# A change to a kernel

A Trainium2 kernel in raw Bass. Each change is traced through the code before it is run; then its result is given, and at the end why.

## The kernel

This version passes the check below. Parts that the changes do not touch are left out, as marked.

~~~python
from contextlib import ExitStack
import concourse.bass as bass
from concourse import mybir
ALU = mybir.AluOpType
ACT = mybir.ActivationFunctionType
AX = mybir.AxisListType
F32 = mybir.dt.float32
F32R = mybir.dt.float32r
I32 = mybir.dt.int32
P = 128
TILE = 512
SUB = TILE // P
LAG = 4
WIDE = 4096.0
EPS = 1e-5
ZERO_POINT = 128.0
def macaron_kernel(nc, x, wa, ba, wb, bb, wc, bc, wd, bd, wy, by, gamma, beta,
                   q1, s1, b1, q2, s2, b2, out):
    B, S, D = x.shape
    N = wa.shape[1]
    F = q1.shape[1]
    NT = B * S // TILE
    KC = D // P
    FC = F // P
    PAIRS = (NT - 4) // 2
    HALF = FC // 2
    SUMS = HALF + 1
    assert KC == 2 and 2 * N == P and S == 2 * TILE and FC == 8 and NT % 2 == 0
    assert s1.shape[0] == KC and s2.shape[0] == FC
    x_view = x.rearrange("b s d -> (b s) d").rearrange("(t a p) d -> p t a d", p=P, a=SUB)
    out_view = out.rearrange("b s d -> (b s) d").rearrange("(t a p) d -> p t a d", p=P, a=SUB)
    R_S1, R_B1 = 0, KC * FC
    R_S2 = R_B1 + FC
    R_B2 = R_S2 + FC * KC
    R_GAMMA = R_B2 + KC
    R_BETA = R_GAMMA + KC
    R_AB = R_BETA + KC
    R_C = R_AB + 1
    ROWS = R_C + 1
    with ExitStack() as ctx:
        def sb(name, shape, dt=F32):
            return ctx.enter_context(nc.sbuf_tensor(name, shape, dt))
        def sem(name):
            return ctx.enter_context(nc.semaphore(name))
        resid = sb("resid", [P, NT, SUB, D])
        q1_int = sb("q1_int", [P, KC, F], I32)
        q2_int = sb("q2_int", [P, FC, D], I32)
        q1_sb = sb("q1_sb", [P, KC, F], F32R)
        q1_low = sb("q1_low", [P, KC, F], F32R)
        q2_sb = sb("q2_sb", [P, HALF, KC, P], F32R)
        q2_low = sb("q2_low", [P, HALF, KC, P], F32R)
        w2_hi = sb("w2_hi", [P, HALF, KC, P], F32R)
        w2_lo = sb("w2_lo", [P, HALF, KC, P], F32R)
# ... lines 54 to 63 stand in the diff
        minus_half = sb("minus_half", [P, 2 * SUB])
        stats = sb("stats", [P, SUB, 6])
        mean_var = sb("mean_var", [P, SUB, 2])
        var_terms = sb("var_terms", [P, 2 * SUB])
        rstd = sb("rstd", [P, 2 * SUB])
        res_scale = sb("res_scale", [P, SUB])
        res_shift = sb("res_shift", [P, SUB])
        wait_holder = sb("wait_holder", [P, 1])
        xhat = sb("xhat", [P, SUB, D])
        h_full = sb("h_full", [P, KC, TILE])
        h_hi = sb("h_hi", [P, 2, KC, TILE], F32R)
        h_lo = sb("h_lo", [P, 2, KC, TILE], F32R)
        u_sb = sb("u_sb", [P, 2, TILE])
        y_sb = sb("y_sb", [P, 4, TILE])
        g_full = sb("g_full", [P, 2, TILE])
        g_hi = sb("g_hi", [P, 4, TILE], F32R)
        g_lo = sb("g_lo", [P, 4, TILE], F32R)
        z_acc = sb("z_acc", [P, 2, KC, TILE])
        assert HALF * D == KC * TILE
        s2_wide = z_acc[:, 0, :, :].rearrange("p k (j n d) -> p (k j) n d", n=KC, d=P)
        w2_full = z_acc[:, 1, :, :].rearrange("p k (j n d) -> p (k j) n d", n=KC, d=P)
        q2_groups = q2_int[:, :, :].rearrange("p g (n d) -> p g n d", n=KC)
# ... lines 86 to 100 stand in the diff
        rows_loaded = sem("rows_loaded")
        q1_loaded = sem("q1_loaded")
        q2_loaded = sem("q2_loaded")
        mixer_loaded = sem("mixer_loaded")
        ident_zero = sem("ident_zero")
        consts_ready = sem("consts_ready")
# ... lines 107 to 113 left out
        w2_hi_ready = sem("w2_hi_ready")
        w2_ready = sem("w2_ready")
        largest_found = sem("largest_found")
        largest_turned = sem("largest_turned")
# ... lines 118 to 123 stand in the diff
        aggr_done = sem("aggr_done")
        var_ready = sem("var_ready")
        rstd_ready = sem("rstd_ready")
        res_terms = sem("res_terms")
        xhat_ready = sem("xhat_ready")
        resid_scaled = sem("resid_scaled")
        turned = sem("turned")
        turned_out = sem("turned_out")
        h_ready = sem("h_ready")
        fc1_done = sem("fc1_done")
        u_ready = sem("u_ready")
        y_ready = sem("y_ready")
# ... lines 136 to 138 left out
        z_added = [sem(f"z{n}_added") for n in range(KC)]
        back_done = sem("back_done")
        ffn_added = sem("ffn_added")
        ab_done = sem("ab_done")
# ... lines 143 to 152 stand in the diff
            return cols[:, r:r + 1]
        def wait(eng, signal, count):
            if type(count) is not int or count > 0:
                eng.wait_ge(signal, count)
# ... lines 157 to 160 left out
        def over_tiles(eng, tile):
            tile(0, 0, 0, 2)
            tile(1, 1, 1, 2)
            with eng.Fori(0, PAIRS) as i:
                tile(2 * i + 2, 0, 2, 2)
                tile(2 * i + 3, 1, 2, 2)
            tile(NT - 2, 0, 2, 1)
            tile(NT - 1, 1, 2, 0)
        block = ctx.enter_context(nc.Block())
        @block.sync
        def _(sp):
            sp.wait_ge(rows_zero, 1)
            small = [(s1.rearrange("k (c p) -> (k c) p", p=P), R_S1, KC * FC),
                     (b1.rearrange("(c p) -> c p", p=P), R_B1, FC),
                     (s2.rearrange("g (n p) -> (g n) p", p=P), R_S2, FC * KC),
                     (b2.rearrange("(n p) -> n p", p=P), R_B2, KC),
                     (gamma.rearrange("(k p) -> k p", p=P), R_GAMMA, KC),
                     (beta.rearrange("(k p) -> k p", p=P), R_BETA, KC)]
# ... lines 179 to 195 stand in the diff
            sp.wait_ge(stored, 16 * NT)
        @block.gpsimd
        def _(pool):
            nc.gpsimd.memset(rows[:, :], 0.0).then_inc(rows_zero, 1)
            nc.gpsimd.memset(ident[:, :], 0.0).then_inc(ident_zero, 1)
            pool.wait_ge(ident_zero, 1)
# ... lines 202 to 211 stand in the diff
                                        ALU.pow).then_inc(rstd_ready, 1)
            def h_low(ln, ff, par, c):
                pool.wait_ge(turned_out, 2 * ln + (c + 1))
                wait(pool, fc1_done, FC * ff - FC)
                nc.gpsimd.tensor_tensor(h_lo[:, par, c, :], h_full[:, c, :], h_hi[:, par, c, :].bitcast(F32),
                                        ALU.subtract).then_inc(h_ready, 1)
            def g_low(step, slot):
                pool.wait_ge(g_hi_ready, step + 1)
# ... lines 220 to 225 stand in the diff
                    for f in range(FC):
                        if before or f >= 1:
# ... lines 228 to 266 stand in the diff
            for n in range(KC):
                nc.scalar.activation(q2_sb[:, :, n, :], q2_groups[:, (1 - n) * HALF:(2 - n) * HALF, n, :],
                                     ACT.Copy, bias=-ZERO_POINT).then_inc(q2_ready, 1)
                nc.scalar.activation(w2_full[:, :, n, :], q2_groups[:, n * HALF:(n + 1) * HALF, n, :],
                                     ACT.Copy, bias=-ZERO_POINT).then_inc(w2_int_ready, 1)
# ... lines 272 to 286 stand in the diff
                wait(act, y_ready, step - 1)
                nc.scalar.activation(u_sb[:, f % 2, :], ps_fc1[:, f % 2, 0, :], ACT.Identity,
                                     bias=col(R_B1 + f), scale=col(R_S1 + f)).then_inc(u_ready, 1)
            def silu(step, slot):
                act.wait_ge(y_ready, step + 1)
                wait(act, g_ready, step - 1)
                nc.scalar.activation(g_full[:, slot % 2, :], y_sb[:, slot % 4, :], ACT.Silu)
# ... lines 294 to 299 stand in the diff
                    for f in range(FC):
                        first_group(FC * ff + f, f)
                        if before or f >= 1:
# ... lines 303 to 332 stand in the diff
        def _(dve):
            def statistics(t, blocks=range(SUB)):
                for a in blocks:
                    last = nc.vector.bn_stats(stats[:, a, :], resid[:, t, a, :])
                if blocks[-1] == SUB - 1:
                    last.then_inc(stats_done, 1)
            def variance(ln, twice):
                dve.wait_ge(stats_done, ln + 1)
                nc.vector.memset(wait_holder[:, :], 0.0)
                for a in range(SUB):
                    last = nc.vector.bn_aggr(mean_var[:, a, :], stats[:, a, :])
                last.then_inc(aggr_done, 1)
                dve.wait_ge(aggr_done, ln + 1)
                last = nc.vector.tensor_scalar(var_terms[:, 0:SUB], mean_var[:, :, 1], EPS, None, ALU.add)
                if twice:
                    last = nc.vector.tensor_scalar(var_terms[:, SUB:2 * SUB], mean_var[:, :, 1], 1.0 + EPS,
                                                   EPS * EPS, ALU.mult, ALU.add)
                last.then_inc(var_ready, 1)
            def normalise(ln, t, twice, blocks=range(SUB)):
                if blocks[0] == 0:
                    dve.wait_ge(rstd_ready, ln + 1)
                    wait(dve, turned, 2 * ln)
                at = SUB if twice else 0
                for a in blocks:
                    last = nc.vector.tensor_scalar(xhat[:, a, :], resid[:, t, a, :], mean_var[:, a, 0:1],
                                                   rstd[:, at + a:at + a + 1], ALU.subtract, ALU.mult)
                if blocks[-1] == SUB - 1:
                    last.then_inc(xhat_ready, 1)
            def residual(ff, t, blocks=range(SUB)):
                if blocks[0] == 0:
                    nc.vector.tensor_scalar(res_scale[:, :], rstd[:, 0:SUB], 0.5, 1.0, ALU.mult, ALU.add)
                    nc.vector.scalar_tensor_tensor(out=res_shift[:, :], in0=mean_var[:, :, 0], scalar=-0.5,
                                                   in1=rstd[:, 0:SUB], op0=ALU.mult,
                                                   op1=ALU.mult).then_inc(res_terms, 1)
                    dve.wait_ge(res_terms, ff + 1)
                for a in blocks:
                    last = nc.vector.tensor_scalar(resid[:, t, a, :], resid[:, t, a, :], res_scale[:, a:a + 1],
                                                   res_shift[:, a:a + 1], ALU.mult, ALU.add)
                if blocks[-1] == SUB - 1:
                    last.then_inc(resid_scaled, 1)
            def second_group(step, f):
                dve.wait_ge(u_ready, step + 1)
                wait(dve, g_hi_ready, step - 3)
                nc.vector.scalar_tensor_tensor(out=y_sb[:, f % 4, :], in0=ps_fc1[:, f % 2, 1, :],
                                               scalar=col(R_S1 + FC + f), in1=u_sb[:, f % 2, :],
                                               op0=ALU.mult, op1=ALU.add).then_inc(y_ready, 1)
            def add_group(step, ff, g, par):
                for n in range(KC):
# ... lines 381 to 383 left out
                    z, bank, scale = z_acc[:, par, n, :], ps_z[:, n, :], col(R_S2 + KC * g + n)
                    if added_before(g, n) == 0:
                        wait(dve, back_done, 2 * ff - 2)
                    else:
                        dve.wait_ge(z_added[n], SUMS * ff + added_before(g, n))
                    if in_sum(g, n) and n == 0:
                        op = nc.vector.tensor_scalar(z, bank, col(R_B2 + n), None, ALU.add)
                    elif in_sum(g, n):
                        op = nc.vector.tensor_tensor(z, bank, z, ALU.add)
                    elif g == 0:
                        op = nc.vector.tensor_scalar(z, bank, scale, col(R_B2 + n), ALU.mult, ALU.add)
                    else:
                        op = nc.vector.scalar_tensor_tensor(out=z, in0=bank, scalar=scale, in1=z,
                                                            op0=ALU.mult, op1=ALU.add)
                    op.then_inc(z_added[n], 1)
            def add_ffn(ff, t, half):
                dve.wait_ge(back_done, 2 * ff + (half + 1))
                dve.wait_ge(resid_scaled, ff + 1)
                part = resid[:, t, 2 * half:2 * half + 2, :]
                nc.vector.scalar_tensor_tensor(out=part, in0=ps_back[:, :].rearrange("p (a d) -> p a d", a=2),
                                               scalar=0.25, in1=part, op0=ALU.mult,
                                               op1=ALU.add).then_inc(ffn_added, 1)
            def feed_forward(ff0, ln0):
                def tile(t, par, before, behind):
                    ff, ln = t + ff0, t + ln0
                    for f in range(FC):
                        second_group(FC * ff + f, f)
                        if before or f >= LAG:
                            g = (f - LAG) % FC
                            if f >= LAG:
# ... lines 414 to 453 stand in the diff
                                        op=ALU.max, apply_absolute_value=True)
                dve.wait_ge(q2_ready, KC)
                nc.vector.tensor_reduce(out=largest[:, 1:2], in_=q2_sb[:, :, :, :].bitcast(F32), axis=AX.XYZ,
# ... lines 457 to 461 left out
                nc.vector.tensor_reduce(out=largest[0:1, 3:4], in_=ps_z[0:1, 0, 0:P], axis=AX.X,
                                        op=ALU.max).then_inc(largest_found, 1)
                dve.wait_ge(largest_found, 3)
                nc.vector.tensor_scalar(wide_flag[:, :], largest[0:1, 3:4], WIDE, None,
# ... lines 466 to 474 stand in the diff
                with dve.If(wide > 0):
                    chunks = [(q1_low[:, k, :], q1_sb[:, k, :], q1_int[:, k, :]) for k in range(KC)]
                    chunks += [(q2_low[:, :, n, :], q2_sb[:, :, n, :],
                                q2_groups[:, (1 - n) * HALF:(2 - n) * HALF, n, :]) for n in range(KC)]
                    for i, (low, high, whole) in enumerate(chunks):
                        nc.vector.tensor_scalar(whole.bitcast(F32), whole, -ZERO_POINT, None,
                                                ALU.add).then_inc(wide_full, 1)
                        dve.wait_ge(wide_full, i + 1)
                        nc.vector.tensor_tensor(low, whole.bitcast(F32), high.bitcast(F32),
                                                ALU.subtract).then_inc(wide_ready, 1)
            feed_forward(0, 0)
            def scan(t, par):
                dve.wait_ge(b_ready, t + 1)
                nc.vector.scalar_tensor_tensor(out=drive[:, par, :], in0=a_sb[:, par, :], scalar=1.0,
                                               in1=b_sb[:, par, :], op0=ALU.subtract,
                                               op1=ALU.mult).then_inc(drive_ready, 1)
                dve.wait_ge(drive_ready, t + 1)
# ... lines 492 to 531 stand in the diff
                for i, (w, v) in enumerate(pairs):
                    last = nc.tensor.matmul(out, w, v, start=start and i == 0, stop=stop and i == len(pairs) - 1)
                return last
            def fc1(step, ff, f, par):
                if f == 0:
                    pe.wait_ge(h_ready, 2 * ff + 2)
                wait(pe, y_ready, step - 1)
                for k in range(KC):
                    last = products(ps_fc1[:, f % 2, k, :],
                                    [(w[:, k, f * P:(f + 1) * P], h[:, par, k, :])
                                     for w in q1_parts for h in (h_hi, h_lo)])
                last.then_inc(fc1_done, 1)
            def fc2(step, ff, g):
                pe.wait_ge(g_ready, step + 1)
                for n in range(KC):
                    first = not in_sum(g, n) or g % HALF == 0
                    if first:
                        wait(pe, z_added[n], SUMS * ff + added_before(g, n))
                    parts = (w2_hi, w2_lo) if in_sum(g, n) else q2_parts
                    products(ps_z[:, n, :], [(w[:, g % HALF, n, :], v[:, g % 4, :])
                                             for w in parts for v in (g_hi, g_lo)],
                             start=first, stop=not in_sum(g, n) or g % HALF == HALF - 1).then_inc(fc2_done, 1)
            def turn_back(ff, par, half):
                for n in range(KC):
                    pe.wait_ge(z_added[n], SUMS * ff + SUMS)
                wait(pe, ffn_added, 2 * ff + half)
                for a in range(2):
                    at = (2 * half + a) * P
                    for n in range(KC):
                        last = nc.tensor.transpose(ps_back[:, a * D + n * P:a * D + (n + 1) * P],
                                                   z_acc[:, par, n, at:at + P], ident[:, :])
                last.then_inc(back_done, 1)
            def feed_forward(ff0, ln0):
                def tile(t, par, before, behind):
                    ff, ln = t + ff0, t + ln0
                    for f in range(FC):
# ... lines 568 to 622 stand in the diff
            pe.wait_ge(largest_found, 2)
            nc.tensor.transpose(ps_z[0:1, 0, 0:P], largest[:, 2:3], ident[:, :]).then_inc(largest_turned, 1)
            pe.wait_ge(cols_ready, 1)
# ... lines 626 to 655 left out
~~~

## The check

Each version is built for the chip and then run in the instruction-level simulator with its race detector on. The run must end, and the outputs must be finite and agree with the reference within bounds. A version can fail by a data race, a semaphore race, a deadlock, NaN or inf, wrong values, a read of memory that it has not written, or a refusal by the build. The simulator fills memory that was never written with NaN and refuses most reads of bytes that still belong to an earlier tile.

## Change 1, to the kernel above

~~~diff
--- before.py
+++ after.py
@@ -54,10 +54,12 @@
         largest = sb("largest", [P, 4])
         wide_flag = sb("wide_flag", [1, 1], I32)
         wab_sb = sb("wab_sb", [P, KC, 2 * N])
-        wc_sb = sb("wc_sb", [P, KC, N])
         wd_sb = sb("wd_sb", [P, KC, D])
-        wy_sb = sb("wy_sb", [N + 1, D])
-        bias_rows = sb("bias_rows", [N + 1, 2, D])
+        wc_parts = sb("wc_parts", [P, KC, 2, N], F32R)
+        wy_hi = sb("wy_hi", [P, D], F32R)
+        wy_lo = sb("wy_lo", [P, D], F32R)
+        bias_parts = sb("bias_parts", [N, 2, D], F32R)
+        ones = sb("ones", [N, P], F32R)
         rows = sb("rows", [ROWS, P])
         cols = sb("cols", [P, ROWS])
         ident = sb("ident", [P, P])
@@ -86,15 +88,22 @@
         assert FC * D == 2 * KC * TILE
         xn = q2_int[:, :, :].bitcast(F32).rearrange("p g d -> p (g d)")\
             .rearrange("p (b k n) -> p b k n", b=2, k=KC)
+        xn_hi, xn_lo = h_hi, h_lo
         a_sb, b_sb, c_sb = u_sb[0:N, :, :], y_sb[0:N, 0:2, :], g_full[0:N, :, :]
-        drive, state = h_full[0:N, :, :], z_acc[0:N, 0, :, :]
-        cs_sb = sb("cs_sb", [N + 1, 2, TILE])
+        drive, state = y_sb[0:N, 2:4, :], z_acc[0:N, 0, :, :]
+        scratch = q1_int[:, :, :].bitcast(F32).rearrange("p k f -> p (k f)").rearrange("p (b n) -> p b n", n=TILE)
+        c_part, c_sum, cs_full = (scratch[0:N, i, :] for i in range(3))
+        cs_parts = sb("cs_parts", [P, 2, TILE], F32R)
+        raw = resid[:, NT - 1, :, :].rearrange("p a d -> p (a d)")
+        bias_raw = raw[0:N, 0:2 * D].rearrange("p (b d) -> p b d", b=2)
+        wy_raw = raw[:, 2 * D:3 * D]
+        wc_raw = raw[:, 3 * D:3 * D + KC * N].rearrange("p (k n) -> p k n", k=KC)
         ps_fc1 = ctx.enter_context(nc.psum_tensor("ps_fc1", [P, 2, KC, TILE], F32))
         ps_z = ctx.enter_context(nc.psum_tensor("ps_z", [P, KC, TILE], F32))
         ps_tr = ctx.enter_context(nc.psum_tensor("ps_tr", [P, TILE], F32))
         ps_back = ctx.enter_context(nc.psum_tensor("ps_back", [P, TILE], F32))
         ps_ab = ps_z[:, 0, :]
-        ps_c = ps_z[0:N, 1, :]
+        ps_c = ps_z[:, 1, :]
         ps_mix = ps_fc1
         x_loaded = [sem("x_loaded_even"), sem("x_loaded_odd")]
         rows_zero = sem("rows_zero")
@@ -118,6 +127,8 @@
         flag_ready = sem("flag_ready")
         wide_full = sem("wide_full")
         wide_ready = sem("wide_ready")
+        raw_zero = sem("raw_zero")
+        mixer_rounded = sem("mixer_rounded")
         mixer_ready = sem("mixer_ready")
         stored = sem("stored")
         stats_done = sem("stats_done")
@@ -143,10 +154,15 @@
         c_done = sem("c_done")
         a_ready = sem("a_ready")
         b_ready = sem("b_ready")
+        c_part_ready = sem("c_part_ready")
+        c_sum_ready = sem("c_sum_ready")
         c_ready = sem("c_ready")
         drive_ready = sem("drive_ready")
         state_ready = sem("state_ready")
         cs_ready = sem("cs_ready")
+        cs_hi_ready = sem("cs_hi_ready")
+        cs_lo_ready = sem("cs_lo_ready")
+        xn_ready = sem("xn_ready")
         mix_done = sem("mix_done")
         mix_added = sem("mix_added")
         def col(r):
@@ -179,17 +195,32 @@
             sp.dma_start(resid[:, 0, :, :], x_view[:, 0, :, :]).then_inc(x_loaded[0], 16)
             for src, r, n in small:
                 sp.dma_start(rows[r:r + n, :], src).then_inc(rows_loaded, 16)
-            for v, r, at in ((ba, R_AB, 0), (bb, R_AB, N), (bc, R_C, 0)):
+            for v, r, at in ((ba, R_AB, 0), (bb, R_AB, N), (bc, R_C, N)):
                 sp.dma_start(rows[r:r + 1, at:at + N], v.rearrange("(a n) -> a n", a=1)).then_inc(rows_loaded, 16)
             for n in range(KC):
                 scales = s2[n * HALF:(n + 1) * HALF, n * P:(n + 1) * P].rearrange("(o j) d -> o j d", o=1)
                 sp.dma_start(s2_wide[:, :, n, :], scales.broadcast_to([P, HALF, P])).then_inc(s2_loaded, 16)
             sp.dma_start(resid[:, 1, :, :], x_view[:, 1, :, :]).then_inc(x_loaded[1], 16)
-            with sp.Fori(0, NT // 2 - 1) as i:
+            for dst, src in ((wab_sb[:, :, 0:N], wa), (wab_sb[:, :, N:2 * N], wb), (wc_raw, wc),
+                             (wd_sb[:, :, :], wd)):
+                sp.dma_start(dst, src.rearrange("(k p) n -> p k n", p=P)).then_inc(mixer_loaded, 16)
+            sp.wait_ge(raw_zero, 1)
+            for at in (0, N):
+                sp.dma_start(wy_raw[at:at + N, :], wy).then_inc(mixer_loaded, 16)
+            for at in (0, 32):
+                for i, v in enumerate((by, bd)):
+                    bias = v.rearrange("(a b n) -> a b n", a=1, b=1).broadcast_to([1, 2, D])
+                    sp.dma_start(bias_raw[at + i:at + i + 1, :, :], bias).then_inc(mixer_loaded, 16)
+            with sp.Fori(0, NT // 2 - 2) as i:
                 for par in range(2):
                     sp.wait_ge(x_loaded[par], 16 * i + 16)
                     sp.dma_start(resid[:, 2 * i + (2 + par), :, :],
                                  x_view[:, 2 * i + (2 + par), :, :]).then_inc(x_loaded[par], 16)
+            sp.wait_ge(mixer_ready, 1)
+            for par in range(2):
+                sp.wait_ge(x_loaded[par], 8 * NT - 16)
+                sp.dma_start(resid[:, NT - 2 + par, :, :],
+                             x_view[:, NT - 2 + par, :, :]).then_inc(x_loaded[par], 16)
             with sp.Fori(0, NT) as t:
                 sp.wait_ge(ffn_added, 2 * t + (2 * NT + 2))
                 sp.dma_start(out_view[:, t, :, :], resid[:, t, :, :]).then_inc(stored, 16)
@@ -202,10 +233,9 @@
             nc.gpsimd.affine_select(out=ident[:, :], in_=ident[:, :], compare_op=ALU.not_equal, fill=1.0,
                                     base=0, pattern=[[-1, P]], channel_multiplier=1).then_inc(consts_ready, 1)
             pool.wait_ge(consts_ready, 1)
-            nc.gpsimd.memset(cs_sb[N:N + 1, :, :], 1.0).then_inc(consts_ready, 1)
+            nc.gpsimd.memset(minus_half[:, :], -0.5).then_inc(consts_ready, 1)
             pool.wait_ge(consts_ready, 2)
-            nc.gpsimd.memset(minus_half[:, :], -0.5).then_inc(consts_ready, 1)
-            pool.wait_ge(consts_ready, 3)
+            nc.gpsimd.memset(bias_raw, 0.0).then_inc(raw_zero, 1)
             def rsqrt(ln, n):
                 pool.wait_ge(var_ready, ln + 1)
                 nc.gpsimd.tensor_tensor(rstd[:, 0:n], var_terms[:, 0:n], minus_half[:, 0:n],
@@ -220,6 +250,19 @@
                 wait(pool, fc2_done, 2 * step - 6)
                 nc.gpsimd.tensor_tensor(g_lo[:, slot % 4, :], g_full[:, slot % 2, :],
                                         g_hi[:, slot % 4, :].bitcast(F32), ALU.subtract).then_inc(g_ready, 1)
+            def xn_low(t, par, c):
+                pool.wait_ge(turned_out, 2 * t + (2 * NT + c + 1))
+                nc.gpsimd.tensor_tensor(xn_lo[:, par, c, :], xn[:, par, c, :], xn_hi[:, par, c, :].bitcast(F32),
+                                        ALU.subtract).then_inc(xn_ready, 1)
+            def cs_low(t, par):
+                pool.wait_ge(cs_hi_ready, t + 1)
+                if type(t) is int and t == NT - 1:
+                    pool.wait_ge(h_ready, 2 * NT + 2)
+                else:
+                    pool.wait_ge(xn_ready, 2 * t + 4)
+                nc.gpsimd.tensor_tensor(cs_parts[N:2 * N, par, :], cs_full, cs_parts[0:N, par, :].bitcast(F32),
+                                        ALU.subtract).then_inc(cs_lo_ready, 1)
+                pool.wait_ge(cs_lo_ready, t + 1)
             def feed_forward(ff0, ln0):
                 def tile(t, par, before, behind):
                     ff, ln = t + ff0, t + ln0
@@ -228,39 +271,40 @@
                             g_low(FC * ff + (f - 1), f + 7)
                         if behind >= 1 and f in (3, 5):
                             h_low(ln + 1, ff + 1, 1 - par, f // 5)
-                        if behind >= 2 and f == 2:
-                            rsqrt(ln + 2, 2 * SUB)
-                rsqrt(ln0, 2 * SUB)
+                        elif ff0 == 0 and f in (3, 5):
+                            xn_low(0, 0, f // 5)
+                        if f == 2 and (behind >= 2 or ff0 == 0):
+                            rsqrt(ln + 2, 2 * SUB if behind >= 2 else SUB)
                 if ff0 == 0:
+                    rsqrt(ln0, 2 * SUB)
                     pool.wait_ge(s2_loaded, 16 * KC)
                     pool.wait_ge(w2_int_ready, KC)
                     nc.gpsimd.tensor_tensor(w2_full, w2_full, s2_wide, ALU.mult).then_inc(w2_full_ready, 1)
-                for c in range(KC):
-                    h_low(ln0, ff0, 0, c)
-                if ff0 == 0:
+                    for c in range(KC):
+                        h_low(ln0, ff0, 0, c)
                     pool.wait_ge(w2_hi_ready, 1)
                     nc.gpsimd.tensor_tensor(w2_lo[:, :, :, :], w2_full, w2_hi[:, :, :, :].bitcast(F32),
                                             ALU.subtract).then_inc(w2_ready, 1)
-                rsqrt(ln0 + 1, 2 * SUB)
+                    rsqrt(ln0 + 1, 2 * SUB)
                 over_tiles(pool, tile)
                 g_low(FC * (ff0 + NT) - 1, 7)
             feed_forward(0, 0)
             def mixer_tile(t, par, before, behind):
-                if behind:
-                    rsqrt(t + (NT + 1), SUB)
-            rsqrt(NT, SUB)
+                if before:
+                    cs_low(t - 1, 1 - par)
+                rsqrt(t + (NT + 2), SUB if behind >= 2 else 2 * SUB)
+                for c in range(KC):
+                    if behind:
+                        xn_low(t + 1, 1 - par, c)
+                    else:
+                        h_low(2 * NT, NT, 0, c)
             over_tiles(pool, mixer_tile)
+            cs_low(NT - 1, 1)
             feed_forward(NT, 2 * NT)
         @block.scalar
         def _(act):
             act.dma_start(q1_int[:, :, :], q1.rearrange("(k p) f -> p k f", p=P)).then_inc(q1_loaded, 16)
             act.dma_start(q2_int[:, :, :], q2.rearrange("(g p) d -> p g d", p=P)).then_inc(q2_loaded, 16)
-            for dst, src in ((wab_sb[:, :, 0:N], wa), (wab_sb[:, :, N:2 * N], wb), (wc_sb[:, :, :], wc),
-                             (wd_sb[:, :, :], wd)):
-                act.dma_start(dst, src.rearrange("(k p) n -> p k n", p=P)).then_inc(mixer_loaded, 16)
-            act.dma_start(wy_sb[0:N, :], wy).then_inc(mixer_loaded, 16)
-            for i, v in enumerate((by, bd)):
-                act.dma_start(bias_rows[N:N + 1, i, :], v.rearrange("(a n) -> a n", a=1)).then_inc(mixer_loaded, 16)
             act.wait_ge(q1_loaded, 16)
             nc.scalar.activation(q1_sb[:, :, :], q1_int[:, :, :], ACT.Copy, bias=-ZERO_POINT).then_inc(q1_ready, 1)
             act.wait_ge(q2_loaded, 16)
@@ -272,15 +316,15 @@
             act.wait_ge(rows_turned, 1)
             nc.scalar.activation(cols[:, :], ps_back[:, 0:ROWS], ACT.Copy).then_inc(cols_ready, 1)
             act.wait_ge(cols_ready, 1)
-            def affine(ln, ff, par, c, outs=(0, 1)):
+            def affine(ln, ff, par, c, outs=(0, 1), bank=ps_tr):
                 if 0 in outs:
                     act.wait_ge(turned, 2 * ln + (c + 1))
                     wait(act, h_ready, 2 * ff + (c - 1))
-                    nc.scalar.activation(h_full[:, c, :], ps_tr[:, :], ACT.Identity, bias=col(R_BETA + c),
+                    nc.scalar.activation(h_full[:, c, :], bank[:, :], ACT.Identity, bias=col(R_BETA + c),
                                          scale=col(R_GAMMA + c))
                 if 1 in outs:
                     wait(act, fc1_done, FC * ff - FC)
-                    nc.scalar.activation(h_hi[:, par, c, :], ps_tr[:, :], ACT.Identity, bias=col(R_BETA + c),
+                    nc.scalar.activation(h_hi[:, par, c, :], bank[:, :], ACT.Identity, bias=col(R_BETA + c),
                                          scale=col(R_GAMMA + c)).then_inc(turned_out, 1)
             def first_group(step, f):
                 act.wait_ge(fc1_done, step + 1)
@@ -294,6 +338,14 @@
                 wait(act, fc2_done, 2 * step - 6)
                 nc.scalar.activation(g_hi[:, slot % 4, :], y_sb[:, slot % 4, :],
                                      ACT.Silu).then_inc(g_hi_ready, 1)
+            def turn_out(t, par, c, outs=(0, 1), bank=ps_tr):
+                if 0 in outs:
+                    act.wait_ge(turned, 2 * t + (2 * NT + c + 1))
+                    nc.scalar.activation(xn[:, par, c, :], bank[:, :], ACT.Copy)
+                if 1 in outs:
+                    if type(t) is int and t == 0:
+                        act.wait_ge(fc1_done, FC * (NT - 1))
+                    nc.scalar.activation(xn_hi[:, par, c, :], bank[:, :], ACT.Copy).then_inc(turned_out, 1)
             def feed_forward(ff0, ln0):
                 def tile(t, par, before, behind):
                     ff, ln = t + ff0, t + ln0
@@ -303,30 +355,33 @@
                             silu(FC * ff + (f - 1), f + 7)
                         if behind and f in (0, 1, 3, 4):
                             affine(ln + 1, ff + 1, 1 - par, f // 3, (f % 3,))
-                for c in range(KC):
-                    affine(ln0, ff0, 0, c)
+                        elif ff0 == 0 and f in (0, 1, 3, 4):
+                            turn_out(0, 0, f // 3, (f % 3,))
+                if ff0 == 0:
+                    for c in range(KC):
+                        affine(ln0, ff0, 0, c)
                 over_tiles(act, tile)
                 silu(FC * (ff0 + NT) - 1, 7)
             feed_forward(0, 0)
-            def turn_out(t, par, c):
-                act.wait_ge(turned, 2 * t + (2 * NT + c + 1))
-                wait(act, mix_done, 2 * t - 2)
-                nc.scalar.activation(xn[:, par, c, :], ps_tr[:, :], ACT.Copy).then_inc(turned_out, 1)
             def mixer_tile(t, par, before, behind):
                 act.wait_ge(ab_done, t + 1)
-                wait(act, cs_ready, t)
                 nc.scalar.activation(a_sb[:, par, :], ps_ab[0:N, :], ACT.Sigmoid,
                                      bias=cols[0:N, R_AB:R_AB + 1]).then_inc(a_ready, 1)
                 nc.scalar.activation(b_sb[:, par, :], ps_ab[N:2 * N, :], ACT.Identity,
                                      bias=cols[N:2 * N, R_AB:R_AB + 1]).then_inc(b_ready, 1)
                 act.wait_ge(c_done, t + 1)
-                nc.scalar.activation(c_sb[:, par, :], ps_c, ACT.Tanh,
-                                     bias=cols[0:N, R_C:R_C + 1]).then_inc(c_ready, 1)
-                if behind:
-                    for c in range(KC):
-                        turn_out(t + 1, 1 - par, c)
-            for c in range(KC):
-                turn_out(0, 0, c)
+                nc.scalar.activation(c_part, ps_c[N:2 * N, :], ACT.Identity,
+                                     bias=cols[N:2 * N, R_C:R_C + 1]).then_inc(c_part_ready, 1)
+                for c in range(KC):
+                    if behind:
+                        turn_out(t + 1, 1 - par, c, bank=(ps_tr, ps_back)[c])
+                    else:
+                        affine(2 * NT, NT, 0, c, bank=(ps_tr, ps_back)[c])
+                act.wait_ge(c_sum_ready, t + 1)
+                nc.scalar.activation(c_sb[:, par, :], c_sum, ACT.Tanh).then_inc(c_ready, 1)
+                act.wait_ge(cs_ready, t + 1)
+                wait(act, mix_done, 2 * t - 2)
+                nc.scalar.activation(cs_parts[0:N, par, :], cs_full, ACT.Copy).then_inc(cs_hi_ready, 1)
             over_tiles(act, mixer_tile)
             feed_forward(NT, 2 * NT)
         @block.vector
@@ -414,40 +469,63 @@
                                 add_group(FC * ff + (f - LAG), ff, g, par)
                             else:
                                 add_group(FC * ff + (f - LAG), ff - 1, g, 1 - par)
+                        if ff0 and not before and f == 0:
+                            for half in range(2):
+                                add_mixer(NT - 1, 1, half)
                         if behind >= 1 and f == 0:
                             residual(ff + 1, t + 1, range(2, SUB))
-                        if behind >= 2:
-                            if f == 1 and ff0 == 0:
+                        if ff0 == 0 and not before and f == 3:
+                            prepare_mixer()
+                        if behind >= 2 or ff0 == 0:
+                            t2, twice = (t + 2, True) if behind >= 2 else (1 - behind, False)
+                            if f == 1 and twice and ff0 == 0:
                                 dve.wait_ge(x_loaded[par], 8 * t + (32 if par == 0 else 24))
                             if f in (1, 2):
-                                statistics(t + 2, range(2 * f - 2, 2 * f))
+                                statistics(t2, range(2 * f - 2, 2 * f))
                             if f == 2:
-                                variance(ln + 2, True)
+                                variance(ln + 2, twice)
                             if f in (4, 5):
-                                normalise(ln + 2, t + 2, True, range(2 * f - 8, 2 * f - 6))
-                            if f == 6:
+                                normalise(ln + 2, t2, twice, range(2 * f - 8, 2 * f - 6))
+                            if f == 6 and twice:
                                 residual(ff + 2, t + 2, range(2))
                         if before and f in (5, 7):
                             add_ffn(ff - 1, t - 1, (f - 5) // 2)
                 if ff0 == 0:
                     dve.wait_ge(x_loaded[0], 16)
-                statistics(0)
-                variance(ln0, True)
-                normalise(ln0, 0, True)
-                residual(ff0, 0)
-                if ff0 == 0:
+                    statistics(0)
+                    variance(ln0, True)
+                    normalise(ln0, 0, True)
+                    residual(ff0, 0)
                     prepare_weights()
                     dve.wait_ge(x_loaded[1], 16)
-                statistics(1)
-                variance(ln0 + 1, True)
-                normalise(ln0 + 1, 1, True)
-                residual(ff0 + 1, 1, range(2))
+                    statistics(1)
+                    variance(ln0 + 1, True)
+                    normalise(ln0 + 1, 1, True)
+                    residual(ff0 + 1, 1, range(2))
                 over_tiles(dve, tile)
                 end = ff0 + NT
                 for f in range(LAG):
                     add_group(FC * end + f - LAG, end - 1, FC + f - LAG, 1)
                 for half in range(2):
                     add_ffn(end - 1, NT - 1, half)
+            def prepare_mixer():
+                nc.vector.tensor_scalar(ones[:, :], ident[0:N, :], 0.0, 1.0, ALU.mult, ALU.add)
+                dve.wait_ge(mixer_loaded, 16 * 10)
+                nc.vector.tensor_copy(wc_parts[:, :, 0, :], wc_raw)
+                nc.vector.tensor_copy(wy_hi[:, :], wy_raw)
+                nc.vector.tensor_copy(bias_parts[:, :, :], bias_raw).then_inc(mixer_rounded, 1)
+                dve.wait_ge(mixer_rounded, 1)
+                nc.vector.tensor_tensor(wc_parts[:, :, 1, :], wc_raw, wc_parts[:, :, 0, :].bitcast(F32),
+                                        ALU.subtract)
+                nc.vector.tensor_tensor(wy_lo[:, :], wy_raw, wy_hi[:, :].bitcast(F32), ALU.subtract)
+                nc.vector.tensor_tensor(bias_parts[32:34, :, :], bias_raw[32:34, :, :],
+                                        bias_parts[32:34, :, :].bitcast(F32),
+                                        ALU.subtract).then_inc(mixer_ready, 1)
+            def add_mixer(t, par, half):
+                dve.wait_ge(mix_done, 2 * t + (half + 1))
+                part = resid[:, t, 2 * half:2 * half + 2, :]
+                nc.vector.tensor_tensor(part, ps_mix[:, par, half, :].rearrange("p (a d) -> p a d", a=2), part,
+                                        ALU.add).then_inc(mix_added, 1)
             def prepare_weights():
                 dve.wait_ge(q1_ready, 1)
                 nc.vector.tensor_reduce(out=largest[:, 0:1], in_=q1_sb[:, :, :].bitcast(F32), axis=AX.XY,
@@ -466,9 +544,6 @@
                                         ALU.is_ge).then_inc(flag_ready, 1)
                 dve.wait_ge(w2_full_ready, 1)
                 nc.vector.tensor_copy(w2_hi[:, :, :, :], w2_full).then_inc(w2_hi_ready, 1)
-                dve.wait_ge(mixer_loaded, 16 * 7)
-                nc.vector.tensor_tensor(wy_sb[N:N + 1, :], bias_rows[N:N + 1, 0, :], bias_rows[N:N + 1, 1, :],
-                                        ALU.add).then_inc(mixer_ready, 1)
                 dve.wait_ge(cols_ready, 1)
                 dve.wait_ge(flag_ready, 1)
                 wide = dve.value_load(wide_flag[0:1, 0:1], min_val=0, max_val=1)
@@ -492,40 +567,36 @@
                 nc.vector.tensor_tensor_scan(state[:, par, :], a_sb[:, par, :], drive[:, par, :],
                                              state[:, 0, TILE - 1:TILE] if par else 0.0,
                                              ALU.mult, ALU.subtract).then_inc(state_ready, 1)
+            def mixer_tile(t, par, before, behind):
+                twice = behind < 2
+                t2 = 1 - behind if twice else t + 2
+                statistics(t2)
+                variance(t + (NT + 2), twice)
+                scan(t, par)
+                dve.wait_ge(c_part_ready, t + 1)
+                nc.vector.tensor_tensor(c_sum, ps_c[0:N, :], c_part, ALU.add).then_inc(c_sum_ready, 1)
+                normalise(t + (NT + 2), t2, twice)
+                if twice:
+                    residual(NT + t2, t2, range(2 if t2 else SUB))
+                if before:
+                    for half in range(2):
+                        add_mixer(t - 1, 1 - par, half)
                 dve.wait_ge(state_ready, t + 1)
                 dve.wait_ge(c_ready, t + 1)
-                wait(dve, mix_done, 2 * t - 2)
-                nc.vector.tensor_tensor(cs_sb[0:N, par, :], c_sb[:, par, :], state[:, par, :],
-                                        ALU.mult).then_inc(cs_ready, 1)
-            def add_mixer(t, par, half):
-                dve.wait_ge(mix_done, 2 * t + (half + 1))
-                part = resid[:, t, 2 * half:2 * half + 2, :]
-                nc.vector.tensor_tensor(part, ps_mix[:, par, half, :].rearrange("p (a d) -> p a d", a=2), part,
-                                        ALU.add).then_inc(mix_added, 1)
-            def mixer_tile(t, par, before, behind):
-                if behind:
-                    statistics(t + 1)
-                    variance(t + (NT + 1), False)
-                    normalise(t + (NT + 1), t + 1, False)
-                scan(t, par)
-                for half in range(2):
-                    add_mixer(t, par, half)
-            statistics(0)
-            variance(NT, False)
-            normalise(NT, 0, False)
+                wait(dve, cs_lo_ready, t)
+                nc.vector.tensor_tensor(cs_full, c_sb[:, par, :], state[:, par, :], ALU.mult).then_inc(cs_ready, 1)
             over_tiles(dve, mixer_tile)
-            dve.wait_ge(mix_added, 2 * NT)
             feed_forward(NT, 2 * NT)
         @block.tensor
         def _(pe):
-            pe.wait_ge(consts_ready, 3)
+            pe.wait_ge(consts_ready, 1)
             pe.wait_ge(rows_loaded, 16 * 9)
             nc.tensor.transpose(ps_back[:, 0:ROWS], rows[:, :], ident[0:ROWS, 0:ROWS]).then_inc(rows_turned, 1)
-            def turn(ln, c):
+            def turn(ln, c, bank=ps_tr, banks=1):
                 pe.wait_ge(xhat_ready, ln + 1)
-                wait(pe, turned_out, 2 * ln + c)
+                wait(pe, turned_out, 2 * ln + (c - banks + 1))
                 for a in range(SUB):
-                    last = nc.tensor.transpose(ps_tr[:, a * P:(a + 1) * P], xhat[:, a, c * P:(c + 1) * P],
+                    last = nc.tensor.transpose(bank[:, a * P:(a + 1) * P], xhat[:, a, c * P:(c + 1) * P],
                                                ident[:, :])
                 last.then_inc(turned, 1)
             def products(out, pairs, start=True, stop=True):
@@ -568,55 +639,73 @@
                         fc1(FC * ff + f, ff, f, par)
                         if before or f >= LAG:
                             fc2(FC * ff + (f - LAG), ff if f >= LAG else ff - 1, (f - LAG) % FC)
-                        if behind and f in (0, 3):
+                        if (behind or ff0 == 0) and f in (0, 3):
                             turn(ln + 1, f // 3)
+                        if ff0 and not before and f == 0:
+                            y_products(NT - 1, 1)
+                            pe.wait_ge(mix_added, 2 * NT)
                         if before and f in (4, 6):
                             turn_back(ff - 1, 1 - par, (f - 4) // 2)
-                if ff0:
-                    for c in range(KC):
-                        turn(ln0, c)
                 over_tiles(pe, tile)
                 end = ff0 + NT
                 for f in range(LAG):
                     fc2(FC * end + f - LAG, end - 1, FC + f - LAG)
-                for half in range(2):
-                    turn_back(end - 1, 1, half)
+                    if ff0 == 0 and f < 2:
+                        if f == 0:
+                            pe.wait_ge(mixer_ready, 1)
+                            pe.wait_ge(turned_out, 2 * NT + 2)
+                            pe.wait_ge(y_ready, FC * NT - 1)
+                        d_products(0, 0, f)
+                if ff0:
+                    for half in range(2):
+                        turn_back(end - 1, 1, half)
+            def d_products(t, par, half):
+                nc.tensor.matmul(ps_mix[:, par, half, :], ones[:, :],
+                                 bias_parts[:, :, :].rearrange("p b d -> p (b d)"), start=True, stop=False,
+                                 skip_group_check=True)
+                for a in range(2):
+                    at = (2 * half + a) * P
+                    for k in range(KC):
+                        nc.tensor.matmul(ps_mix[:, par, half, a * D:(a + 1) * D], xn[:, par, k, at:at + P],
+                                         wd_sb[:, k, :], start=False, stop=False, skip_group_check=True)
+            def y_products(t, par):
+                pe.wait_ge(cs_lo_ready, t + 1)
+                for a in range(SUB):
+                    for w in (wy_hi, wy_lo):
+                        mm = nc.tensor.matmul(ps_mix[:, par, a // 2, (a % 2) * D:(a % 2 + 1) * D],
+                                              cs_parts[:, par, a * P:(a + 1) * P], w[:, :], start=False,
+                                              stop=a % 2 == 1 and w is wy_lo, skip_group_check=True)
+                    if a % 2:
+                        mm.then_inc(mix_done, 1)
             def mixer_tile(t, par, before, behind):
                 pe.wait_ge(turned_out, 2 * t + (2 * NT + 2))
-                wait(pe, b_ready, t)
-                for k in range(KC):
-                    last = nc.tensor.matmul(ps_ab, wab_sb[:, k, :], xn[:, par, k, :],
-                                            start=k == 0, stop=k == KC - 1)
-                last.then_inc(ab_done, 1)
-                wait(pe, c_ready, t)
-                for k in range(KC):
-                    last = nc.tensor.matmul(ps_c, wc_sb[:, k, :], xn[:, par, k, :],
-                                            start=k == 0, stop=k == KC - 1)
-                last.then_inc(c_done, 1)
-                wait(pe, mix_added, 2 * t - 2)
-                for a in range(SUB):
-                    for k in range(KC):
-                        nc.tensor.matmul(ps_mix[:, par, a // 2, (a % 2) * D:(a % 2 + 1) * D],
-                                         xn[:, par, k, a * P:(a + 1) * P], wd_sb[:, k, :],
-                                         start=a % 2 == 0 and k == 0, stop=False, skip_group_check=True)
-                if behind:
-                    for c in range(KC):
-                        turn(t + (NT + 1), c)
-                pe.wait_ge(cs_ready, t + 1)
-                for a in range(SUB):
-                    mm = nc.tensor.matmul(ps_mix[:, par, a // 2, (a % 2) * D:(a % 2 + 1) * D],
-                                          cs_sb[:, par, a * P:(a + 1) * P], wy_sb[:, :],
-                                          start=False, stop=a % 2 == 1, skip_group_check=True)
-                    if a % 2:
-                        mm.then_inc(mix_done, 1)
+                if before:
+                    pe.wait_ge(b_ready, t)
+                else:
+                    pe.wait_ge(z_added[0], SUMS * NT)
+                products(ps_ab, [(wab_sb[:, k, :], xn[:, par, k, :]) for k in range(KC)]).then_inc(ab_done, 1)
+                pe.wait_ge(xn_ready, 2 * t + 2)
+                if before:
+                    pe.wait_ge(c_sum_ready, t)
+                else:
+                    pe.wait_ge(z_added[1], SUMS * NT)
+                products(ps_c, [(wc_parts[:, k, :, :].rearrange("p b n -> p (b n)"), v[:, par, k, :])
+                                for k in range(KC) for v in (xn_hi, xn_lo)]).then_inc(c_done, 1)
+                if not before:
+                    for half in range(2):
+                        turn_back(NT - 1, 1, half)
+                    pe.wait_ge(ffn_added, 2 * NT)
+                turn(t + (NT + 1), 0, ps_tr, 2 if before else 1)
+                turn(t + (NT + 1), 1, ps_back, 2)
+                if before:
+                    y_products(t - 1, 1 - par)
+                    wait(pe, mix_added, 2 * t - 2)
+                    for half in range(2):
+                        d_products(t, par, half)
             def program():
                 feed_forward(0, 0)
-                pe.wait_ge(mixer_ready, 1)
-                for c in range(KC):
-                    turn(NT, c)
-                pe.wait_ge(ffn_added, 2 * NT)
                 over_tiles(pe, mixer_tile)
-                pe.wait_ge(mix_added, 2 * NT)
+                pe.wait_ge(mix_added, 2 * NT - 2)
                 feed_forward(NT, 2 * NT)
             for c in range(KC):
                 turn(0, c)
~~~

### Trace

1. The diff, in order.
- SBUF: `wc_sb`, `wy_sb`, `bias_rows`, `cs_sb` go. `wc_parts`, `wy_hi`, `wy_lo`, `bias_parts`, `ones`, `cs_parts` come, all F32R.
- Aliases: `xn_hi, xn_lo = h_hi, h_lo`; `drive` moves to `y_sb[0:N, 2:4]`; `c_part`, `c_sum`, `cs_full` lie in `q1_int`; raw mixer weights lie in `resid[:, NT-1]`; `ps_c` covers the whole bank.
- Ten semaphores are added, among them `raw_zero`, `mixer_rounded`, `xn_ready` and the `c_`/`cs_` stages.
- SP: `bc` goes to columns N on; ten mixer DMAs; the last two x loads follow `mixer_ready`.
- Pool: `raw_zero` memset, `xn_low`, `cs_low`, rsqrt through the phase boundaries.
- ACT: `bank` argument, split `turn_out`, new mixer tile.
- DVE: `prepare_mixer`, statistics across boundaries, `add_mixer` one tile late.
- PE: `turn` gets banks, `d_products`, `y_products`, new order of the mixer.

2. Space. Removed per partition: 512 + 1024 + 2048 + 4096 = 7680 bytes. Added: 1024 + 1024 + 1024 + 2048 + 512 + 4096 = 9728. Growth is 2048 bytes. NT is not printed, so no total can be formed.

3. Raw area. `raw` has 4D = 1024 columns: bias 0:512, wy 512:768, wc 768:896. Could a DMA precede the memset? `sp.wait_ge(raw_zero, 1)` stands before the bias DMAs, and the earlier wc DMA uses other columns. `mixer_loaded` receives 4 + 2 + 4 = 10 DMAs, matching `16 * 10`. Rows 2..31 and 34..63 hold memset zeros, so no NaN enters the ones product.

4. x loads. Tile par gives 16; the loop has NT/2-2 trips, making 8NT-16, exactly the later wait. The final load gives 8NT. DVE at t = NT-4 waits 8t+32 = 8NT; at t = NT-3 it waits 8t+24 = 8NT. `mixer_ready` comes from tile 0, f = 3, so SP cannot block that DVE wait in a cycle. The raw readers are earlier in the DVE FIFO than the incrementing op, so the overwrite is ordered.

5. `prepare_mixer` values. Hi copies precede `mixer_rounded`, which is awaited before the subtractions. Bias rows 32, 33 become raw minus hi; rows 0, 1 stay hi. Ones times the 64 rows gives by+bd in two parts over both 256-column halves. `ident` reaches DVE through PE, whose `consts_ready` wait precedes the `rows_turned` and `cols_ready` chain. That is sound.

6. LayerNorm numbering. Phase 1 prologue does ln 0, 1; tile t does ln t+2, so NT-2 and NT-1 do NT (tile 0) and NT+1 (tile 1), single. Mixer tile t does t+NT+2: at 0 it is tile 2; at NT-2 it is ln 2NT, tile 0, twice; at NT-1 it is 2NT+1, tile 1, twice. Pool uses SUB and 2*SUB under the same conditions. Residual blocks 0:2 of tile 1 are done there and 2:4 at f = 0 of phase 2. Tiles 0 and 1 got their mixer sums in mixer tiles 1 and 2.

7. Turn banks. At t = 0, `turn(NT+1, 0, ps_tr, 1)` waits `turned_out` 2NT+2, both evacuations of ln NT. `ps_back` is taken after `ffn_added` 2NT. At t > 0 the waits are 2ln-1 and 2ln, the ACT reads of `ps_tr` and `ps_back` for ln-1. In phase 2, `turn(2NT+1, 0)` waits 4NT+2, which also frees `ps_back` before `turn_back`.

8. xn buffers. `turn_out(0)` writes `h_hi[0]` after `fc1_done` FC*(NT-1), the last fc1 of tile NT-2. In mixer tile t ACT overwrites `xn[1-par]`, which `d_products(t-1)` reads. Is that read finished? ACT has waited `ab_done` t+1; that matmul follows `d_products(t-1)`, and the Trainium skill on TensorE says matmuls complete in program order. Pool's h_lo write follows `turned_out`, hence the same event. Pool's reads of older xn precede `xn_ready`, which PE awaits a tile earlier.

9. The c path. `ps_c[0:N]` is wc_hi times xn, `ps_c[N:2N]` wc_lo times xn; the bias is at `cols[N:2N, R_C]`, where `bc` now lands. ACT reads first, then DVE after `c_part_ready`; no two engines share the bank. PE rewrites after `c_sum_ready` t. `c_sum` is rewritten only after `c_ready` was awaited. DVE has one PSUM input.

10. The cs path. `cs_full` is rewritten after `cs_lo_ready` t; ACT writes `cs_parts[0:N, par]` after `mix_done` 2t-2, i.e. `y_products(t-2)`; Pool follows `cs_hi_ready`. Pool's `xn_ready` wait for t-1 asks 2t+2, reached by `xn_low(t)` one tile before; the final call asks `h_ready` 2NT+2, from its own `h_low`. The operand rises from partitions 0:64 to 64:128 on Pool. Is this legal? Both inputs start at 0 and the output at 64. The Trainium skill on GPSIMD speaks of cores working on their native partitions and does not say whether an output may start elsewhere; this remains open.

11. Aliased buffers. `drive` overwrites y slots 2, 3: DVE waits `b_ready`, issued by ACT after its last silu. `a_sb[par]` lost `cs_ready` at the tile head, but ACT awaits `cs_ready` t at the end of the preceding tile. `c_sb` in `g_full`: PE awaited all `g_ready` before ab. `state` uses `z_acc[0]`, while the pending `turn_back(NT-1)` reads `z_acc[1]`.

12. `ps_mix` on `ps_fc1`. `d_products(0)` in half 0 waits `y_ready` FC*NT-1, covering step FC*NT-2, f = 6. `d_products(1)` uses half 1, after `z_added` SUMS*NT. A later one waits `mix_added` 2t-2. At the end fc1 f = 0 uses half 0 after 2NT-2; `y_products(NT-1)` uses half 1, and `mix_added` 2NT precedes fc1 f = 1. The start flag is on the full 512-column ones product, so partial sums are not cleared.

13. Cycles. Mixer tile t: PE ab, c; DVE scan, c_sum; PE turns from xhat of tile t-1; ACT turn_out; Pool `cs_low(t-1)` then rsqrt; DVE normalise; PE `y(t-1)`; DVE `add_mixer(t-1)`, cs; ACT cs_hi. Each need points to an earlier item. At t = 0 `turn_back` needs `add_ffn`, which DVE reaches before its mixer tile. In phase 2 DVE does `second_group(0)` before `add_mixer`, and PE did fc1(0) before `y_products`; no cycle.

14. Weighing. No fault was met. The riskiest new accesses are the ps_fc1 alias at the end of the mixer, closed by `pe.wait_ge(mix_added, 2 * NT)`, and the partition-shifted Pool write, whose inputs are ordered by `pool.wait_ge(cs_hi_ready, t + 1)` but which is open as to legality. The forecast is a pass.

Verdict before the run: it passes the check (chance of passing: 80 in 100).

### Result

The version passed the check.

## Why change 1 passed

A near version failed with a data race:

~~~text
PsumBankConflict: PSUM bank conflict (core 0): PE WRITE(ps_fc1) and the earlier DVE READ(ps_fc1) both use PSUM bank 0, partitions 0-31, and nothing orders them: the earlier instruction is DVE instruction #1025 and engine PE is only synchronized with DVE instructions through #1013.
Prior Instruction I-3425 : DVE TensorTensor wait:S[mix_done]>=29 out=[dt.float32@resid_set+14336:[[16384, 128], [1, 512]]] in=[dt.float32@ps_fc1_set:[[2048, 128], [1, 512]], dt.float32@resid_set+14336:[[16384, 128], [1, 512]]] op=AluOpType.add  update:S[mix_added]++1
[cut]
~~~

From that version to this one:

~~~diff
--- before.py
+++ after.py
@@ -706,4 +706,5 @@
                 feed_forward(0, 0)
                 over_tiles(pe, mixer_tile)
+                pe.wait_ge(mix_added, 2 * NT - 2)
                 feed_forward(NT, 2 * NT)
             for c in range(KC):
~~~

The easiest place to break is PSUM bank 0 at the end of the mixer, because `ps_mix = ps_fc1`. DVE now adds tile t-1 one tile late, so `add_mixer(NT - 2, 0, half)` runs inside mixer tile NT-1. PE's next `fc1`, f = 0, writes `ps_fc1[:, 0, 0, :]`. Its own waits, `h_ready` and `y_ready` step-1 = 127, do not cover those adds.

The message gives NT = 16: `resid` holds 16384 elements per partition, 1024 per tile, and offset 14336 is tile 14. I-3425 waits `mix_done` 29 = 2*14+1, so it is half 0 of tile 14 and raises `mix_added` to 29. Without `pe.wait_ge(mix_added, 2 * NT - 2)`, PE was ordered only through DVE #1013 while this read was #1025. With the line PE waits for 30, both halves of tile 14. Tile 15 is added later and uses the other parity's banks; `pe.wait_ge(mix_added, 2 * NT)` after `y_products(NT - 1, 1)` covers it before f = 1.

The deciding rule is that accesses by two engines to one PSUM bank and quadrant must be ordered. The message enforces it, and the Trainium skill on PSUM says the same.

The trace in hindsight. The forecast was right. Step 12 decided it: "fc1 f = 0 uses half 0 after 2NT-2" is the wait the near version lacks. Step 14 is false in "closed by `pe.wait_ge(mix_added, 2 * NT)`" for the whole alias: that line guards f = 1 and comes after f = 0 has written bank 0; 2NT-2 = 30 guards f = 0. Step 1 is false in "Ten semaphores are added": the diff adds seven, `raw_zero`, `mixer_rounded`, `c_part_ready`, `c_sum_ready`, `cs_hi_ready`, `cs_lo_ready` and `xn_ready`. Step 10 left open whether Pool may write partitions 64 on from inputs at 0; the build and simulator accept it, and the chip was not run. Step 2's open NT is 16 by the message.

To carry over. When the evacuation of an aliased PSUM buffer is moved one tile later, recount at the phase boundary what the next writer of each bank waits for. Do this per parity, since a later full-count wait does not guard a write issued before it.
